# A change to a kernel

A Trainium2 kernel in Tile for eight cores. Each change is traced through the code before it is run; then its result is given, and at the end why.

## The inputs

From the reference program:

~~~python
kernel_name = 'mk_adj_resnorm_d2_adj_r2_614c04'
~~~

The reference program's inputs, by name, type and shape, before any split over the cores:

~~~text
x: bfloat16 [8, 1024, 128]
adj: bfloat16 [1024, 1024]
L0_gnn_Theta1: bfloat16 [640, 128]
L0_gnn_bias: bfloat16 [128]
L1_gnn_W: bfloat16 [128, 128]
L1_gnn_a_src: bfloat16 [128, 1]
L1_gnn_a_dst: bfloat16 [128, 1]
~~~

## The kernel

This version passes the check below.

~~~python
import concourse.bass as bass
import concourse.tile as tile
from concourse import mybir
from concourse.masks import make_identity
F32 = mybir.dt.float32
BF = mybir.dt.bfloat16
ALU = mybir.AluOpType
ACT = mybir.ActivationFunctionType
ENG = mybir.EngineType
P = 128
T = 8
N = 1024
PARTS = [(0, 4), (4, 8)]
def input_shard_spec():
    return {"x": (("core_a", "core_b", "hbm"), None, None)}
def kernel(tc, ins, outs):
    nc = tc.nc
    x, adj = ins["x"], ins["adj"]
    theta, bias = ins["L0_gnn_Theta1"], ins["L0_gnn_bias"]
    W, a_src, a_dst = ins["L1_gnn_W"], ins["L1_gnn_a_src"], ins["L1_gnn_a_dst"]
    out = outs[0]
    mm = nc.tensor.matmul
    with (
        tc.tile_pool(name="c", bufs=1) as c,
        tc.tile_pool(name="w", bufs=3) as wk,
        tc.tile_pool(name="pt", bufs=2, space=bass.MemoryType.PSUM) as pt,
        tc.tile_pool(name="pm", bufs=6, space=bass.MemoryType.PSUM) as pm,
        tc.manual_schedule(engines={ENG.PE, ENG.DVE, ENG.Activation}),
    ):
        xn = c.tile([P, T, P], BF, name="xn")
        nc.sync.dma_start(out=xn[:], in_=x[0].rearrange("(p t) f -> p t f", t=T))
        A = [c.tile([P, N], BF, name=f"A{t}") for t in range(T)]
        adjv = adj[:, :].rearrange("(p t) w -> p t w", t=T)
        for t in range(T):
            nc.sync.dma_start(out=A[t][:], in_=adjv[:, t, :])
        Wt = c.tile([P, P], BF, name="Wt")
        nc.scalar.dma_start(out=Wt[:], in_=W[:, :])
        av = c.tile([P, 2], BF, name="av")
        nc.scalar.dma_start(out=av[:, 0:1], in_=a_src[:, :])
        nc.scalar.dma_start(out=av[:, 1:2], in_=a_dst[:, :])
        th = c.tile([P, 5, P], BF, name="th")
        nc.scalar.dma_start(out=th[:], in_=theta[:, :].rearrange("(k f) o -> f k o", f=P))
        nc.scalar.preload_act_table_set("natural_log_exp_and_others")
        warm = c.tile([P, 512], BF, name="warm")
        nc.vector.memset(warm[:], 0.0)
        brow = c.tile([P, 4, P], BF, name="brow")
        nc.vector.memset(brow[:], 0.0)
        onr = c.tile([P, P], BF, name="onr")
        nc.vector.memset(onr[:], 0.0)
        nc.vector.memset(onr[0:1, :], 1.0)
        eps = c.tile([P, 1], F32, name="eps")
        nc.vector.memset(eps[:], 1e-5)
        ident = c.tile([P, P], BF, name="ident")
        make_identity(nc, ident[:])
        nid = c.tile([P, P], BF, name="nid")
        nc.gpsimd.tensor_scalar(nid[:], ident[:], -1.0, None, ALU.mult)
        cm = c.tile([P, P], BF, name="cm")
        nc.gpsimd.tensor_scalar(cm[:], ident[:], -1.0 / P, None, ALU.add)
        nc.gpsimd.dma_start(out=brow[0:1, :, :], in_=bias[:].unsqueeze(0).unsqueeze(0).to_broadcast([1, 4, P]))
        wps = pm.tile([P, 512], F32, name="wps", tag="m")
        for k in range(6):
            mm(wps[:], lhsT=warm[:, 0:P], rhs=warm[:], start=True, stop=True)
        Wx = c.tile([P, P], BF, name="Wx")
        wp = pt.tile([P, 2, P], F32, name="wp", tag="t")
        mm(wp[:, 0, :], lhsT=cm[:], rhs=Wt[:], start=True, stop=True)
        mm(wp[:, 1, :], lhsT=Wt[:], rhs=cm[:], start=True, stop=True)
        wT = c.tile([P, P], BF, name="wT")
        nc.vector.tensor_copy(wT[:], wp[:, 1, :])
        nc.vector.tensor_copy(Wx[:], wp[:, 0, :])
        wa = c.tile([P, 2], BF, name="wa")
        wa_ps = pt.tile([P, 2], F32, name="wa_ps", tag="t")
        mm(wa_ps[:], lhsT=wT[:], rhs=av[:], start=True, stop=True)
        nc.vector.tensor_copy(wa[:], wa_ps[:])
        t24 = c.tile([P, P], F32, name="t24")
        nc.gpsimd.tensor_add(t24[:], th[:, 2, :], th[:, 4, :])
        thA = c.tile([P, P], BF, name="thA")
        nc.gpsimd.tensor_sub(thA[:], th[:, 0, :], t24[:])
        thB = c.tile([P, P], BF, name="thB")
        nc.gpsimd.tensor_add(thB[:], th[:, 1, :], th[:, 3, :])
        thC = c.tile([P, P], BF, name="thC")
        nc.gpsimd.tensor_scalar(thC[:], t24[:], 2.0, None, ALU.mult)
        xT = c.tile([P, T, P], BF, name="xT")
        x1_ps = [pm.tile([P, 512], F32, name=f"x1_ps{h}", tag="m") for h in range(2)]
        z_ps = [pm.tile([P, 4, P], F32, name=f"z_ps{h}", tag="m") for h in range(2)]
        y_ps = [pm.tile([P, 4, P], F32, name=f"y_ps{h}", tag="m") for h in range(2)]
        mk = [c.tile([P, N], BF, name=f"mk{t}") for t in range(T)]
        mT = c.tile([P, T, T, P], BF, name="mT")
        def strided(tl, t):
            return tl[:].rearrange("p (q s) -> p q s", s=T)[:, :, t]
        def mask_tile(t):
            nc.vector.tensor_scalar(mk[t][:], A[t][:], 0.0, None, ALU.is_gt)
            nc.vector.tensor_tensor(strided(mk[t], t), strided(A[t], t), nid[:], ALU.is_gt)
        def mask_transpose(t):
            m_ps = pt.tile([P, T, P], BF, name="m_ps", tag="t")
            for s in range(T):
                nc.tensor.transpose(m_ps[:, s, :], strided(mk[t], s), ident[:])
            if t in (1, 4, 7):
                nc.vector.tensor_copy(mT[:, :, t, :], m_ps[:])
            else:
                nc.scalar.copy(mT[:, :, t, :], m_ps[:])
        for t in range(T):
            for h in range(2):
                mm(x1_ps[h][:], lhsT=xn[:, t, :], rhs=A[t][:, h * 512:(h + 1) * 512], start=(t == 0), stop=(t == T - 1))
            mask_tile(t)
            if t == 0:
                xT_ps = pt.tile([P, T, P], BF, name="xT_ps", tag="t")
                for k in range(T):
                    nc.tensor.transpose(xT_ps[:, k, :], xn[:, k, :], ident[:])
                nc.scalar.copy(xT[:], xT_ps[:])
            else:
                if t == 5:
                    for h in range(2):
                        mm(z_ps[h][:], lhsT=onr[:], rhs=brow[:], start=True, stop=False, skip_group_check=True)
                        for k in range(4):
                            mm(z_ps[h][:, k, :], lhsT=xT[:, h * 4 + k, :], rhs=thA[:], start=False, stop=False, skip_group_check=True)
                            mm(y_ps[h][:, k, :], lhsT=xT[:, h * 4 + k, :], rhs=thB[:], start=(k == 0), stop=False, skip_group_check=True)
                mask_transpose(t - 1)
        x1 = c.tile([P, T, P], BF, name="x1")
        for h in range(2):
            src = x1_ps[h][:].rearrange("f (p t) -> f t p", t=T)
            dst = x1[:, :, h * 64:(h + 1) * 64]
            if h == 0:
                nc.scalar.copy(dst, src)
            else:
                nc.vector.tensor_copy(dst, src)
        mask_transpose(T - 1)
        y = c.tile([P, T, P], BF, name="y")
        for t in range(T):
            mm(y_ps[t // 4][:, t % 4, :], lhsT=x1[:, t, :], rhs=thC[:], start=False, stop=True, skip_group_check=True)
        nc.scalar.copy(y[:, 0:4, :], y_ps[0][:])
        nc.vector.tensor_copy(y[:, 4:8, :], y_ps[1][:])
        r = c.tile([P, T, P], BF, name="r")
        rT = c.tile([P, T, P], BF, name="rT")
        xp = c.tile([P, T, P], BF, name="xp")
        R = c.tile([P, T, P], BF, name="R")
        hv = c.tile([P, T, P + 1], BF, name="hv")
        q = c.tile([P, T], F32, name="q")
        v = c.tile([P, T], F32, name="v")
        vr = c.tile([P, T], F32, name="vr")
        rs = c.tile([P, T], F32, name="rs")
        nm = c.tile([P, T], F32, name="nm")
        Rc = c.tile([P, T], BF, name="Rc")
        ee = c.tile([P, T, 2], F32, name="ee")
        def hop2(h, s0, s1):
            for s in range(s0, s1):
                for k in range(4):
                    mm(z_ps[h][:, k, :], lhsT=strided(A[s], h * 4 + k), rhs=y[:, s, :], start=False, stop=(s == T - 1), skip_group_check=True)
        def stats(src, nt, rs_ap, nm_ap):
            st = wk.tile([P, nt, 6], F32, name="st", tag="st")
            mv = wk.tile([P, nt, 2], F32, name="mv", tag="mv")
            for k in range(nt):
                nc.vector.bn_stats(st[:, k, :], src(k))
            for k in range(nt):
                nc.vector.bn_aggr(mv[:, k, :], st[:, k, :])
            nc.scalar.activation(rs_ap, mv[:, :, 1], ACT.Ln, bias=eps[:])
            nc.scalar.activation(rs_ap, rs_ap, ACT.Exp, scale=-0.5)
            nc.vector.scalar_tensor_tensor(nm_ap, mv[:, :, 0], -1.0, rs_ap, ALU.mult, ALU.mult)
        def ln1_a(h):
            hs = slice(h * 4, h * 4 + 4)
            nc.vector.scalar_tensor_tensor(r[:, hs, :], z_ps[h][:], 0.0, xn[:, hs, :], ALU.max, ALU.add)
            tp = pt.tile([P, 4, P], BF, name="tp", tag="t")
            for k in range(4):
                nc.tensor.transpose(tp[:, k, :], r[:, h * 4 + k, :], ident[:])
            nc.scalar.copy(rT[:, hs, :], tp[:])
            stats(lambda k: r[:, h * 4 + k, :], 4, rs[:, hs], nm[:, hs])
        def ln1_b(h):
            hs = slice(h * 4, h * 4 + 4)
            e_ps = pt.tile([P, 4, 2], F32, name="e_ps", tag="t")
            for k in range(4):
                mm(e_ps[:, k, :], lhsT=rT[:, h * 4 + k, :], rhs=wa[:], start=True, stop=True)
            nc.vector.tensor_tensor(ee[:, hs, :], e_ps[:], rs[:, hs].unsqueeze(2).to_broadcast([P, 4, 2]), ALU.mult)
            nc.scalar.activation(Rc[:, hs], ee[:, hs, 0], ACT.Exp, scale=0.8)
            nc.scalar.activation(q[:, hs], ee[:, hs, 1], ACT.Exp, scale=-0.8)
            nc.scalar.activation(v[:, hs], ee[:, hs, 1], ACT.Exp)
            R_ps = pm.tile([P, 4, P], F32, name="R_ps", tag="m")
            for k in range(4):
                mm(R_ps[:, k, :], lhsT=Rc[:, h * 4 + k:h * 4 + k + 1].to_broadcast([P, P]), rhs=ident[:], start=True, stop=True)
            h_ps = pm.tile([P, 4, P], F32, name="h_ps", tag="m")
            for k in range(4):
                mm(h_ps[:, k, :], lhsT=rT[:, h * 4 + k, :], rhs=Wx[:], start=True, stop=True)
            nc.scalar.copy(R[:, hs, :], R_ps[:])
            nc.vector.tensor_tensor(vr[:, hs], v[:, hs], rs[:, hs], ALU.mult)
            nc.vector.tensor_copy(hv[:, hs, P:P + 1], v[:, hs].unsqueeze(2))
            for k in range(4):
                t = h * 4 + k
                nc.scalar.activation(hv[:, t, 0:P], h_ps[:, k, :], ACT.Copy, scale=vr[:, t:t + 1])
            for k in range(4):
                t = h * 4 + k
                nc.gpsimd.tensor_scalar(xp[:, t, :], r[:, t, :], rs[:, t:t + 1], nm[:, t:t + 1], ALU.mult, ALU.add)
        hop2(0, 0, 8)
        hop2(1, 0, 4)
        ln1_a(0)
        hop2(1, 4, 8)
        ln1_a(1)
        ln1_b(0)
        ln1_b(1)
        def attend(i0, i1):
            nt = i1 - i0
            nb = (nt + 2) // 3
            at = [pm.tile([P, 3, P + 1], F32, name="at_ps", tag="m") for _ in range(nb)]
            for s in range(T):
                pr = wk.tile([P, nt, P], BF, name="pr", tag="pr")
                nc.vector.tensor_scalar(pr[:], R[:, i0:i1, :], q[:, s:s + 1], None, ALU.max)
                pp = wk.tile([P, nt, P], BF, name="pp", tag="pp")
                nc.vector.tensor_tensor(pp[:], pr[:], mT[:, s, i0:i1, :], ALU.mult)
                for k in range(nt):
                    mm(at[k // 3][:, k % 3, :], lhsT=pp[:, k, :], rhs=hv[:, s, :], start=(s == 0 and k % 3 == 0), stop=(s == T - 1), skip_group_check=True)
            return at
        def epilogue(part, i0, i1, at):
            nt = i1 - i0
            rd = wk.tile([P, nt], F32, name="rd", tag="rd")
            for b in range(len(at)):
                w = min(3, nt - 3 * b)
                nc.vector.reciprocal(rd[:, 3 * b:3 * b + w], at[b][:, 0:w, P])
            E = wk.tile([P, nt, P], BF, name="E", tag="E")
            G = wk.tile([P, nt, P], BF, name="G", tag="G")
            for k in range(nt):
                nc.scalar.activation(E[:, k, :], at[k // 3][:, k % 3, 0:P], ACT.Exp, scale=rd[:, k:k + 1])
                nc.scalar.activation(G[:, k, :], at[k // 3][:, k % 3, 0:P], ACT.Relu, scale=rd[:, k:k + 1])
            nc.vector.tensor_scalar(E[:], E[:], 1.0, None, ALU.min)
            r2 = pm.tile([P, nt, P], F32, name="r2", tag="m")
            mm(r2[:], lhsT=ident[:], rhs=xp[:, i0:i1, :], start=True, stop=False)
            mm(r2[:], lhsT=ident[:], rhs=G[:], start=False, stop=False)
            mm(r2[:], lhsT=ident[:], rhs=E[:], start=False, stop=True)
            rs2 = wk.tile([P, nt], F32, name="rs2", tag="rs2")
            nm2 = wk.tile([P, nt], F32, name="nm2", tag="nm2")
            stats(lambda k: r2[:, k, :], nt, rs2[:], nm2[:])
            ot = c.tile([P, nt, P], BF, name=f"ot{part}")
            for k in range(nt):
                if k % 2 == 0:
                    nc.vector.tensor_scalar(ot[:, k, :], r2[:, k, :], rs2[:, k:k + 1], nm2[:, k:k + 1], ALU.mult, ALU.add)
                else:
                    nc.scalar.activation(ot[:, k, :], r2[:, k, :], ACT.Identity, scale=rs2[:, k:k + 1], bias=nm2[:, k:k + 1])
            every = c.tile([P, 8, nt, P], BF, name=f"every{part}")
            with tc.collective(replica_groups=[list(range(8))], shared_outs=[every[:]], sems=1) as cc:
                (recv,) = cc.sems
                inc = cc.remote_dma_broadcast_einops(every[:], ot[:], remote_sem=recv, repeat="R p t f -> S p R t f")
                cc.wait_inc(recv, inc, acquire=[every[:]])
            ov = out[:, :, :].rearrange("b (p t) f -> p b t f", t=T)
            for b in range(2):
                nc.sync.dma_start(out=ov[:, 4 * b:4 * b + 4, i0:i1, :], in_=every[:, 4 * b:4 * b + 4, :, :])
        ats = []
        for (i0, i1) in PARTS:
            ats.append(attend(i0, i1))
        for part, (i0, i1) in enumerate(PARTS):
            epilogue(part, i0, i1, ats[part])
~~~

## The check

Each version is built for the chip and then run in the instruction-level simulator with its race detector on. The run must end, and the outputs must be finite and agree with the reference within bounds. A version can fail by a data race, a semaphore race, a deadlock, NaN or inf, wrong values, a read of memory that it has not written, or a refusal by the build. The simulator fills memory that was never written with NaN and refuses most reads of bytes that still belong to an earlier tile. Tile gives a tile its slot at its first write; tiles of one tag take their slots in the order in which the code first writes them, while other ready work may be reordered; a deadlock over slots is found when the kernel is built.

## Change 1, to the kernel above

~~~diff
--- before.py
+++ after.py
@@ -10,7 +10,76 @@
 P = 128
 T = 8
 N = 1024
-PARTS = [(0, 4), (4, 8)]
+PARTS = [(0, 3), (3, 6), (6, 8)]
+VERBOSE = True
+ACT_S = [(5, 6, 7), (1, 3, 5, 7), (1, 3, 5, 7)]
+class Plan:
+    LAT = 0.14
+    def __init__(self, banks):
+        self.ops, self.names, self.banks = [], {}, banks
+    def op(self, name, eng, dur, fn, deps=(), uses=(), at=0.0):
+        assert name not in self.names, name
+        alts = {eng: dur} if isinstance(eng, str) else eng
+        self.names[name] = len(self.ops)
+        self.ops.append([name, alts, fn, tuple(deps), tuple(uses), at])
+    def run(self, held, start):
+        ops, names, lat = self.ops, self.names, self.LAT
+        n = len(ops)
+        succ = [[] for _ in ops]
+        for i, o in enumerate(ops):
+            for d in o[3]:
+                succ[names[d]].append(i)
+        prio = [0.0] * n
+        seen, topo = set(), []
+        def visit(i):
+            if i in seen:
+                return
+            seen.add(i)
+            for j in succ[i]:
+                visit(j)
+            topo.append(i)
+        for i in range(n):
+            visit(i)
+        for i in topo:
+            prio[i] = min(ops[i][1].values()) + max([prio[j] + lat for j in succ[i]], default=0.0)
+        users = {}
+        for i, o in enumerate(ops):
+            for k in o[4]:
+                users.setdefault(k, []).append(i)
+        end, when = {}, []
+        free = dict.fromkeys("PAVG", start)
+        live = {k: None for k in held}
+        bank_free = [start] * (self.banks - len(held))
+        left = set(range(n))
+        while left:
+            cand = []
+            for i in left:
+                name, alts, fn, deps, uses, at = ops[i]
+                if any(names[d] not in end for d in deps):
+                    continue
+                t = max([at] + [end[names[d]] + lat for d in deps])
+                need = [k for k in uses if k not in live]
+                if len(need) > len(bank_free):
+                    continue
+                if need:
+                    t = max([t] + sorted(bank_free)[:len(need)])
+                e, f, b = min((max(t, free[e]) + d, e, max(t, free[e])) for e, d in alts.items())
+                cand.append((b, i, e, f))
+            first = min(x[0] for x in cand)
+            b, i, f, e = max((x for x in cand if x[0] <= first + 0.06), key=lambda x: prio[x[1]])
+            name, alts, fn, deps, uses, at = ops[i]
+            for k in uses:
+                if k not in live:
+                    live[k] = None
+                    bank_free.remove(min(bank_free))
+            free[e] = f
+            end[i] = f
+            left.discard(i)
+            when.append((b, len(when), i, e))
+            for k in uses:
+                if all(j in end for j in users[k]):
+                    bank_free.append(max(end[j] for j in users[k]) + lat)
+        return [(b, ops[i][0], ops[i][2], e, end[i]) for b, _, i, e in sorted(when)]
 def input_shard_spec():
     return {"x": (("core_a", "core_b", "hbm"), None, None)}
 def kernel(tc, ins, outs):
@@ -22,13 +91,15 @@
     mm = nc.tensor.matmul
     with (
         tc.tile_pool(name="c", bufs=1) as c,
-        tc.tile_pool(name="w", bufs=3) as wk,
-        tc.tile_pool(name="pt", bufs=2, space=bass.MemoryType.PSUM) as pt,
-        tc.tile_pool(name="pm", bufs=6, space=bass.MemoryType.PSUM) as pm,
-        tc.manual_schedule(engines={ENG.PE, ENG.DVE, ENG.Activation}),
+        tc.tile_pool(name="w", bufs=4) as wk,
+        tc.tile_pool(name="pm", bufs=7, space=bass.MemoryType.PSUM) as pm,
+        tc.tile_pool(name="pd", bufs=1, space=bass.MemoryType.PSUM) as pd,
+        tc.manual_schedule(engines={ENG.PE, ENG.DVE, ENG.Activation, ENG.Pool}),
     ):
         xn = c.tile([P, T, P], BF, name="xn")
         nc.sync.dma_start(out=xn[:], in_=x[0].rearrange("(p t) f -> p t f", t=T))
+        th = c.tile([P, 5, P], BF, name="th")
+        nc.sync.dma_start(out=th[:], in_=theta[:, :].rearrange("(k f) o -> f k o", f=P))
         A = [c.tile([P, N], BF, name=f"A{t}") for t in range(T)]
         adjv = adj[:, :].rearrange("(p t) w -> p t w", t=T)
         for t in range(T):
@@ -38,8 +109,6 @@
         av = c.tile([P, 2], BF, name="av")
         nc.scalar.dma_start(out=av[:, 0:1], in_=a_src[:, :])
         nc.scalar.dma_start(out=av[:, 1:2], in_=a_dst[:, :])
-        th = c.tile([P, 5, P], BF, name="th")
-        nc.scalar.dma_start(out=th[:], in_=theta[:, :].rearrange("(k f) o -> f k o", f=P))
         nc.scalar.preload_act_table_set("natural_log_exp_and_others")
         warm = c.tile([P, 512], BF, name="warm")
         nc.vector.memset(warm[:], 0.0)
@@ -57,181 +126,266 @@
         cm = c.tile([P, P], BF, name="cm")
         nc.gpsimd.tensor_scalar(cm[:], ident[:], -1.0 / P, None, ALU.add)
         nc.gpsimd.dma_start(out=brow[0:1, :, :], in_=bias[:].unsqueeze(0).unsqueeze(0).to_broadcast([1, 4, P]))
-        wps = pm.tile([P, 512], F32, name="wps", tag="m")
-        for k in range(6):
-            mm(wps[:], lhsT=warm[:, 0:P], rhs=warm[:], start=True, stop=True)
-        Wx = c.tile([P, P], BF, name="Wx")
-        wp = pt.tile([P, 2, P], F32, name="wp", tag="t")
-        mm(wp[:, 0, :], lhsT=cm[:], rhs=Wt[:], start=True, stop=True)
-        mm(wp[:, 1, :], lhsT=Wt[:], rhs=cm[:], start=True, stop=True)
-        wT = c.tile([P, P], BF, name="wT")
-        nc.vector.tensor_copy(wT[:], wp[:, 1, :])
-        nc.vector.tensor_copy(Wx[:], wp[:, 0, :])
-        wa = c.tile([P, 2], BF, name="wa")
-        wa_ps = pt.tile([P, 2], F32, name="wa_ps", tag="t")
-        mm(wa_ps[:], lhsT=wT[:], rhs=av[:], start=True, stop=True)
-        nc.vector.tensor_copy(wa[:], wa_ps[:])
+        def keep_warm(n):
+            wps = pd.tile([P, 512], F32, name="wps", tag="d")
+            for _ in range(n):
+                mm(wps[:], lhsT=warm[:, 0:P], rhs=warm[:], start=True, stop=True)
+        keep_warm(5)
         t24 = c.tile([P, P], F32, name="t24")
-        nc.gpsimd.tensor_add(t24[:], th[:, 2, :], th[:, 4, :])
         thA = c.tile([P, P], BF, name="thA")
-        nc.gpsimd.tensor_sub(thA[:], th[:, 0, :], t24[:])
         thB = c.tile([P, P], BF, name="thB")
+        thC = c.tile([P, P], BF, name="thC")
         nc.gpsimd.tensor_add(thB[:], th[:, 1, :], th[:, 3, :])
-        thC = c.tile([P, P], BF, name="thC")
-        nc.gpsimd.tensor_scalar(thC[:], t24[:], 2.0, None, ALU.mult)
         xT = c.tile([P, T, P], BF, name="xT")
-        x1_ps = [pm.tile([P, 512], F32, name=f"x1_ps{h}", tag="m") for h in range(2)]
-        z_ps = [pm.tile([P, 4, P], F32, name=f"z_ps{h}", tag="m") for h in range(2)]
-        y_ps = [pm.tile([P, 4, P], F32, name=f"y_ps{h}", tag="m") for h in range(2)]
+        u = c.tile([P, T, P], BF, name="u")
+        y = c.tile([P, T, P], BF, name="y")
         mk = [c.tile([P, N], BF, name=f"mk{t}") for t in range(T)]
         mT = c.tile([P, T, T, P], BF, name="mT")
+        ps = {}
+        def bank(key, shape, dt=F32):
+            ps[key] = pm.tile(shape, dt, name=key, tag="m")
+            return ps[key]
         def strided(tl, t):
             return tl[:].rearrange("p (q s) -> p q s", s=T)[:, :, t]
-        def mask_tile(t):
-            nc.vector.tensor_scalar(mk[t][:], A[t][:], 0.0, None, ALU.is_gt)
-            nc.vector.tensor_tensor(strided(mk[t], t), strided(A[t], t), nid[:], ALU.is_gt)
-        def mask_transpose(t):
-            m_ps = pt.tile([P, T, P], BF, name="m_ps", tag="t")
-            for s in range(T):
-                nc.tensor.transpose(m_ps[:, s, :], strided(mk[t], s), ident[:])
-            if t in (1, 4, 7):
-                nc.vector.tensor_copy(mT[:, :, t, :], m_ps[:])
-            else:
-                nc.scalar.copy(mT[:, :, t, :], m_ps[:])
-        for t in range(T):
-            for h in range(2):
-                mm(x1_ps[h][:], lhsT=xn[:, t, :], rhs=A[t][:, h * 512:(h + 1) * 512], start=(t == 0), stop=(t == T - 1))
-            mask_tile(t)
-            if t == 0:
-                xT_ps = pt.tile([P, T, P], BF, name="xT_ps", tag="t")
-                for k in range(T):
-                    nc.tensor.transpose(xT_ps[:, k, :], xn[:, k, :], ident[:])
-                nc.scalar.copy(xT[:], xT_ps[:])
-            else:
-                if t == 5:
-                    for h in range(2):
-                        mm(z_ps[h][:], lhsT=onr[:], rhs=brow[:], start=True, stop=False, skip_group_check=True)
-                        for k in range(4):
-                            mm(z_ps[h][:, k, :], lhsT=xT[:, h * 4 + k, :], rhs=thA[:], start=False, stop=False, skip_group_check=True)
-                            mm(y_ps[h][:, k, :], lhsT=xT[:, h * 4 + k, :], rhs=thB[:], start=(k == 0), stop=False, skip_group_check=True)
-                mask_transpose(t - 1)
-        x1 = c.tile([P, T, P], BF, name="x1")
-        for h in range(2):
-            src = x1_ps[h][:].rearrange("f (p t) -> f t p", t=T)
-            dst = x1[:, :, h * 64:(h + 1) * 64]
-            if h == 0:
+        def half(h):
+            return slice(h * 4, h * 4 + 4)
+        def copy(e, dst, src):
+            if e == "A":
                 nc.scalar.copy(dst, src)
             else:
                 nc.vector.tensor_copy(dst, src)
-        mask_transpose(T - 1)
-        y = c.tile([P, T, P], BF, name="y")
-        for t in range(T):
-            mm(y_ps[t // 4][:, t % 4, :], lhsT=x1[:, t, :], rhs=thC[:], start=False, stop=True, skip_group_check=True)
-        nc.scalar.copy(y[:, 0:4, :], y_ps[0][:])
-        nc.vector.tensor_copy(y[:, 4:8, :], y_ps[1][:])
+        for h in range(2):
+            xt = bank(f"xT{h}", [P, 4, P], BF)
+            for k in range(4):
+                nc.tensor.transpose(xt[:, k, :], xn[:, h * 4 + k, :], ident[:])
+            copy("AV"[h], xT[:, half(h), :], xt[:])
+        nc.vector.tensor_add(t24[:], th[:, 2, :], th[:, 4, :])
+        nc.vector.tensor_scalar(thC[:], t24[:], 2.0, None, ALU.mult)
+        nc.gpsimd.tensor_sub(thA[:], th[:, 0, :], t24[:])
+        Wx = c.tile([P, P], BF, name="Wx")
+        wT = c.tile([P, P], BF, name="wT")
+        wa = c.tile([P, 2], BF, name="wa")
+        wp = bank("wp", [P, 2, P])
+        keep_warm(1)
+        mm(wp[:, 0, :], lhsT=cm[:], rhs=Wt[:], start=True, stop=True)
+        mm(wp[:, 1, :], lhsT=Wt[:], rhs=cm[:], start=True, stop=True)
+        keep_warm(1)
+        for h in range(2):
+            up = bank(f"u{h}", [P, 4, P])
+            for k in range(4):
+                mm(up[:, k, :], lhsT=xT[:, h * 4 + k, :], rhs=thC[:], start=(k == 0), stop=True, skip_group_check=True)
+            copy("AV"[h], u[:, half(h), :], up[:])
+        nc.scalar.copy(wT[:], wp[:, 1, :])
+        nc.scalar.copy(Wx[:], wp[:, 0, :])
+        for h in range(2):
+            yp = bank(f"y{h}", [P, 4, P])
+            for k in range(4):
+                mm(yp[:, k, :], lhsT=xT[:, h * 4 + k, :], rhs=thB[:], start=(k == 0), stop=False, skip_group_check=True)
+        for h in range(2):
+            zp = bank(f"z{h}", [P, 4, P])
+            mm(zp[:], lhsT=onr[:], rhs=brow[:], start=True, stop=False, skip_group_check=True)
         r = c.tile([P, T, P], BF, name="r")
         rT = c.tile([P, T, P], BF, name="rT")
         xp = c.tile([P, T, P], BF, name="xp")
         R = c.tile([P, T, P], BF, name="R")
+        dR = c.tile([P, T, P], BF, name="dR")
         hv = c.tile([P, T, P + 1], BF, name="hv")
+        chv = c.tile([P, T, P + 1], BF, name="chv")
         q = c.tile([P, T], F32, name="q")
         v = c.tile([P, T], F32, name="v")
         vr = c.tile([P, T], F32, name="vr")
+        cq = c.tile([P, T], F32, name="cq")
+        nb = c.tile([P, T], F32, name="nb")
         rs = c.tile([P, T], F32, name="rs")
-        nm = c.tile([P, T], F32, name="nm")
         Rc = c.tile([P, T], BF, name="Rc")
+        Rf = c.tile([P, T], F32, name="Rf")
         ee = c.tile([P, T, 2], F32, name="ee")
-        def hop2(h, s0, s1):
-            for s in range(s0, s1):
-                for k in range(4):
-                    mm(z_ps[h][:, k, :], lhsT=strided(A[s], h * 4 + k), rhs=y[:, s, :], start=False, stop=(s == T - 1), skip_group_check=True)
-        def stats(src, nt, rs_ap, nm_ap):
+        plan = Plan(7)
+        op = plan.op
+        MM = 0.06
+        def hop(dst, rhs, h, s):
+            for k in range(4):
+                mm(ps[f"{dst}{h}"][:, k, :], lhsT=strided(A[s], h * 4 + k), rhs=rhs[:, s, :], start=False, stop=(s == T - 1), skip_group_check=True)
+        def mask_gt(t):
+            nc.vector.tensor_scalar(mk[t][:], A[t][:], 0.0, None, ALU.is_gt)
+        def mask_diag(t):
+            nc.vector.tensor_tensor(strided(mk[t], t), strided(A[t], t), nid[:], ALU.is_gt)
+        def mask_tr(t, g):
+            mp = bank(f"m{t}{g}", [P, 4, P], BF)
+            for k in range(4):
+                nc.tensor.transpose(mp[:, k, :], strided(mk[t], g * 4 + k), ident[:])
+        def mask_ev(e, t, g):
+            copy(e, mT[:, half(g), t, :], ps[f"m{t}{g}"][:])
+        def zinit(h):
+            for k in range(4):
+                mm(ps[f"z{h}"][:, k, :], lhsT=xT[:, h * 4 + k, :], rhs=thA[:], start=False, stop=False, skip_group_check=True)
+        def wa_mm():
+            mm(bank("wa", [P, 2])[:], lhsT=wT[:], rhs=av[:], start=True, stop=True)
+        for s in range(T):
+            arr = 13.35 + 0.794 * s
+            for h in range(2):
+                op(f"hop1_{h}{s}", "P", 4 * MM, lambda e, h=h, s=s: hop("y", u, h, s), [f"hop1_{h}{s - 1}"] if s else [], [f"y{h}"], at=arr)
+            op(f"mg{s}", "V", 0.335, lambda e, s=s: mask_gt(s), at=arr)
+            op(f"md{s}", "V", 0.2, lambda e, s=s: mask_diag(s), [f"mg{s}"])
+            for g in range(2):
+                op(f"mt{s}{g}", "P", 4 * MM, lambda e, s=s, g=g: mask_tr(s, g), [f"md{s}"], [f"m{s}{g}"])
+                op(f"mT{s}{g}", {"A": 0.478, "V": 0.331}, None, lambda e, s=s, g=g: mask_ev(e, s, g), [f"mt{s}{g}"], [f"m{s}{g}"])
+        op("wa", "P", 0.05, lambda e: wa_mm(), [], ["wa"], at=15.0)
+        op("wac", "V", 0.07, lambda e: nc.vector.tensor_copy(wa[:], ps["wa"][:]), ["wa"], ["wa"])
+        for h in range(2):
+            op(f"zi{h}", "P", 4 * MM, lambda e, h=h: zinit(h), [], [f"z{h}"], at=14.5)
+            op(f"yv{h}", {"A": 0.478, "V": 0.598}, None, lambda e, h=h: copy(e, y[:, half(h), :], ps[f"y{h}"][:]), [f"hop1_{h}7"], [f"y{h}"])
+            for s in range(T):
+                op(f"hop2_{h}{s}", "P", 4 * MM, lambda e, h=h, s=s: hop("z", y, h, s), [f"yv{s // 4}", f"hop2_{h}{s - 1}" if s else f"zi{h}"], [f"z{h}"])
+        def stats(src, nt):
             st = wk.tile([P, nt, 6], F32, name="st", tag="st")
             mv = wk.tile([P, nt, 2], F32, name="mv", tag="mv")
             for k in range(nt):
                 nc.vector.bn_stats(st[:, k, :], src(k))
             for k in range(nt):
                 nc.vector.bn_aggr(mv[:, k, :], st[:, k, :])
-            nc.scalar.activation(rs_ap, mv[:, :, 1], ACT.Ln, bias=eps[:])
-            nc.scalar.activation(rs_ap, rs_ap, ACT.Exp, scale=-0.5)
-            nc.vector.scalar_tensor_tensor(nm_ap, mv[:, :, 0], -1.0, rs_ap, ALU.mult, ALU.mult)
-        def ln1_a(h):
-            hs = slice(h * 4, h * 4 + 4)
-            nc.vector.scalar_tensor_tensor(r[:, hs, :], z_ps[h][:], 0.0, xn[:, hs, :], ALU.max, ALU.add)
-            tp = pt.tile([P, 4, P], BF, name="tp", tag="t")
+            return mv
+        def rstd(dst, mv):
+            nc.scalar.activation(dst, mv[:, :, 1], ACT.Ln, bias=eps[:])
+            nc.scalar.activation(dst, dst, ACT.Exp, scale=-0.5)
+        mvs = {}
+        def f_r(h):
+            nc.vector.scalar_tensor_tensor(r[:, half(h), :], ps[f"z{h}"][:], 0.0, xn[:, half(h), :], ALU.max, ALU.add)
+        def f_t(h):
+            tp = bank(f"tp{h}", [P, 4, P], BF)
             for k in range(4):
                 nc.tensor.transpose(tp[:, k, :], r[:, h * 4 + k, :], ident[:])
-            nc.scalar.copy(rT[:, hs, :], tp[:])
-            stats(lambda k: r[:, h * 4 + k, :], 4, rs[:, hs], nm[:, hs])
-        def ln1_b(h):
-            hs = slice(h * 4, h * 4 + 4)
-            e_ps = pt.tile([P, 4, 2], F32, name="e_ps", tag="t")
-            for k in range(4):
-                mm(e_ps[:, k, :], lhsT=rT[:, h * 4 + k, :], rhs=wa[:], start=True, stop=True)
-            nc.vector.tensor_tensor(ee[:, hs, :], e_ps[:], rs[:, hs].unsqueeze(2).to_broadcast([P, 4, 2]), ALU.mult)
-            nc.scalar.activation(Rc[:, hs], ee[:, hs, 0], ACT.Exp, scale=0.8)
-            nc.scalar.activation(q[:, hs], ee[:, hs, 1], ACT.Exp, scale=-0.8)
-            nc.scalar.activation(v[:, hs], ee[:, hs, 1], ACT.Exp)
-            R_ps = pm.tile([P, 4, P], F32, name="R_ps", tag="m")
-            for k in range(4):
-                mm(R_ps[:, k, :], lhsT=Rc[:, h * 4 + k:h * 4 + k + 1].to_broadcast([P, P]), rhs=ident[:], start=True, stop=True)
-            h_ps = pm.tile([P, 4, P], F32, name="h_ps", tag="m")
-            for k in range(4):
-                mm(h_ps[:, k, :], lhsT=rT[:, h * 4 + k, :], rhs=Wx[:], start=True, stop=True)
-            nc.scalar.copy(R[:, hs, :], R_ps[:])
-            nc.vector.tensor_tensor(vr[:, hs], v[:, hs], rs[:, hs], ALU.mult)
-            nc.vector.tensor_copy(hv[:, hs, P:P + 1], v[:, hs].unsqueeze(2))
-            for k in range(4):
-                t = h * 4 + k
-                nc.scalar.activation(hv[:, t, 0:P], h_ps[:, k, :], ACT.Copy, scale=vr[:, t:t + 1])
-            for k in range(4):
-                t = h * 4 + k
-                nc.gpsimd.tensor_scalar(xp[:, t, :], r[:, t, :], rs[:, t:t + 1], nm[:, t:t + 1], ALU.mult, ALU.add)
-        hop2(0, 0, 8)
-        hop2(1, 0, 4)
-        ln1_a(0)
-        hop2(1, 4, 8)
-        ln1_a(1)
-        ln1_b(0)
-        ln1_b(1)
-        def attend(i0, i1):
+        def f_st(h):
+            mvs[h] = stats(lambda k: r[:, h * 4 + k, :], 4)
+        def f_e(h):
+            ep = bank(f"e{h}", [P, 4, 2])
+            for k in range(4):
+                mm(ep[:, k, :], lhsT=rT[:, h * 4 + k, :], rhs=wa[:], start=True, stop=True)
+        def f_h(h):
+            hp = bank(f"h{h}", [P, 4, P])
+            for k in range(4):
+                mm(hp[:, k, :], lhsT=rT[:, h * 4 + k, :], rhs=Wx[:], start=True, stop=True)
+        def f_ee(h):
+            nc.vector.tensor_tensor(ee[:, half(h), :], ps[f"e{h}"][:], rs[:, half(h)].unsqueeze(2).to_broadcast([P, 4, 2]), ALU.mult)
+        def f_R(h):
+            rp = bank(f"R{h}", [P, 4, P])
+            for k in range(4):
+                mm(rp[:, k, :], lhsT=Rc[:, h * 4 + k:h * 4 + k + 1].to_broadcast([P, P]), rhs=ident[:], start=True, stop=True)
+        def f_rec(h):
+            with nc.allow_low_precision(reason="bf16 matmul operand"):
+                nc.vector.reciprocal(hv[:, half(h), P:P + 1], rs[:, half(h)].unsqueeze(2))
+        for h in range(2):
+            hs = half(h)
+            op(f"r{h}", "V", 0.602, lambda e, h=h: f_r(h), [f"hop2_{h}7"], [f"z{h}"])
+            op(f"t{h}", "P", 4 * MM, lambda e, h=h: f_t(h), [f"r{h}"], [f"tp{h}"])
+            op(f"rT{h}", {"A": 0.478, "V": 0.331}, None, lambda e, h=h: copy(e, rT[:, half(h), :], ps[f"tp{h}"][:]), [f"t{h}"], [f"tp{h}"])
+            op(f"st{h}", "V", 1.1, lambda e, h=h: f_st(h), [f"r{h}"])
+            op(f"ln{h}", "A", 0.45, lambda e, h=h: rstd(rs[:, half(h)], mvs[h]), [f"st{h}"])
+            op(f"e{h}", "P", 0.1, lambda e, h=h: f_e(h), [f"rT{h}", "wac"], [f"e{h}"])
+            op(f"h{h}", "P", 4 * MM, lambda e, h=h: f_h(h), [f"rT{h}"], [f"h{h}"])
+            op(f"ee{h}", "V", 0.077, lambda e, h=h: f_ee(h), [f"ln{h}", f"e{h}"], [f"e{h}"])
+            op(f"xR{h}", "A", 0.097, lambda e, hs=hs: nc.scalar.activation(Rc[:, hs], ee[:, hs, 0], ACT.Exp, scale=0.8), [f"ee{h}"])
+            op(f"xv{h}", "A", 0.097, lambda e, hs=hs: nc.scalar.activation(v[:, hs], ee[:, hs, 1], ACT.Exp), [f"ee{h}"])
+            op(f"xq{h}", "A", 0.097, lambda e, hs=hs: nc.scalar.activation(q[:, hs], ee[:, hs, 1], ACT.Exp, scale=-0.8), [f"ee{h}"])
+            op(f"Rb{h}", "P", 4 * MM, lambda e, h=h: f_R(h), [f"xR{h}"], [f"R{h}"])
+            op(f"Rv{h}", {"A": 0.478, "V": 0.598}, None, lambda e, h=h: copy(e, R[:, half(h), :], ps[f"R{h}"][:]), [f"Rb{h}"], [f"R{h}"])
+            op(f"hv{h}", {"A": 0.478, "V": 0.598}, None, lambda e, h=h: copy(e, hv[:, half(h), 0:P], ps[f"h{h}"][:]), [f"h{h}"], [f"h{h}"])
+            op(f"rec{h}", "V", 0.094, lambda e, h=h: f_rec(h), [f"ln{h}"])
+            op(f"vr{h}", "V", 0.073, lambda e, hs=hs: nc.vector.tensor_tensor(vr[:, hs], v[:, hs], rs[:, hs], ALU.mult), [f"xv{h}"])
+            op(f"rf{h}", "V", 0.071, lambda e, hs=hs: nc.vector.tensor_copy(Rf[:, hs], Rc[:, hs]), [f"xR{h}"])
+            op(f"cq{h}", "V", 0.073, lambda e, hs=hs: nc.vector.tensor_tensor(cq[:, hs], q[:, hs], vr[:, hs], ALU.mult), [f"xq{h}", f"vr{h}"])
+            op(f"nb{h}", "V", 0.071, lambda e, hs=hs: nc.vector.tensor_scalar(nb[:, hs], cq[:, hs], -1.0, None, ALU.mult), [f"cq{h}"])
+        for t in range(T):
+            h = t // 4
+            if any(t in a for a in ACT_S):
+                op(f"c{t}", "G", 0.577, lambda e, t=t: nc.gpsimd.tensor_scalar(chv[:, t, :], hv[:, t, :], cq[:, t:t + 1], None, ALU.mult), [f"cq{h}", f"hv{h}", f"rec{h}"])
+            op(f"d{t}", "V", 0.163, lambda e, t=t: nc.vector.tensor_scalar(dR[:, t, :], ident[:], Rf[:, t:t + 1], None, ALU.mult), [f"rf{h}"])
+            op(f"x{t}", "G", 0.574, lambda e, t=t: nc.gpsimd.tensor_scalar(xp[:, t, :], r[:, t, :], rs[:, t:t + 1], None, ALU.mult), [f"ln{h}"])
+        tmp = {}
+        count = {}
+        def attn(p, lt, rhs, total):
+            i0, i1 = PARTS[p]
+            n = count.get(p, 0)
+            if n == 0:
+                bank(f"at{p}", [P, 3, P + 1])
+            count[p] = n + 1
+            for k in range(i1 - i0):
+                mm(ps[f"at{p}"][:, k, :], lhsT=lt(k), rhs=rhs, start=(n == 0 and k == 0), stop=(n == total - 1), skip_group_check=True)
+        def f_max(p, s):
+            i0, i1 = PARTS[p]
+            pr = tmp["pr", p, s] = c.tile([P, i1 - i0, P], BF, name=f"pr{p}_{s}")
+            nc.vector.tensor_scalar(pr[:], R[:, i0:i1, :], q[:, s:s + 1], vr[:, s:s + 1], ALU.max, ALU.mult)
+        def f_mul(p, s):
+            i0, i1 = PARTS[p]
+            pp = tmp["pp", p, s] = c.tile([P, i1 - i0, P], BF, name=f"pp{p}_{s}")
+            nc.vector.tensor_tensor(pp[:], tmp["pr", p, s][:], mT[:, s, i0:i1, :], ALU.mult)
+        def f_cR(p, s):
+            i0, i1 = PARTS[p]
+            cp = bank(f"c{p}{s}", [P, i1 - i0, P])
+            for k in range(i1 - i0):
+                mm(cp[:, k, :], lhsT=strided(mk[i0 + k], s), rhs=dR[:, i0 + k, :], start=True, stop=True)
+        def f_ca(p, s):
+            i0, i1 = PARTS[p]
+            pp = tmp["pp", p, s] = c.tile([P, i1 - i0, P], BF, name=f"pa{p}_{s}")
+            nc.scalar.activation(pp[:], ps[f"c{p}{s}"][:], ACT.Relu, scale=vr[:, s:s + 1], bias=nb[:, s:s + 1])
+        def f_g(p):
+            i0, i1 = PARTS[p]
             nt = i1 - i0
-            nb = (nt + 2) // 3
-            at = [pm.tile([P, 3, P + 1], F32, name="at_ps", tag="m") for _ in range(nb)]
-            for s in range(T):
-                pr = wk.tile([P, nt, P], BF, name="pr", tag="pr")
-                nc.vector.tensor_scalar(pr[:], R[:, i0:i1, :], q[:, s:s + 1], None, ALU.max)
-                pp = wk.tile([P, nt, P], BF, name="pp", tag="pp")
-                nc.vector.tensor_tensor(pp[:], pr[:], mT[:, s, i0:i1, :], ALU.mult)
-                for k in range(nt):
-                    mm(at[k // 3][:, k % 3, :], lhsT=pp[:, k, :], rhs=hv[:, s, :], start=(s == 0 and k % 3 == 0), stop=(s == T - 1), skip_group_check=True)
-            return at
-        def epilogue(part, i0, i1, at):
-            nt = i1 - i0
-            rd = wk.tile([P, nt], F32, name="rd", tag="rd")
-            for b in range(len(at)):
-                w = min(3, nt - 3 * b)
-                nc.vector.reciprocal(rd[:, 3 * b:3 * b + w], at[b][:, 0:w, P])
-            E = wk.tile([P, nt, P], BF, name="E", tag="E")
-            G = wk.tile([P, nt, P], BF, name="G", tag="G")
-            for k in range(nt):
-                nc.scalar.activation(E[:, k, :], at[k // 3][:, k % 3, 0:P], ACT.Exp, scale=rd[:, k:k + 1])
-                nc.scalar.activation(G[:, k, :], at[k // 3][:, k % 3, 0:P], ACT.Relu, scale=rd[:, k:k + 1])
+            at = ps[f"at{p}"]
+            rd = c.tile([P, nt], F32, name=f"rd{p}")
+            nc.vector.reciprocal(rd[:], at[:, 0:nt, P])
+            g = tmp["g", p] = c.tile([P, nt, P], BF, name=f"g{p}")
+            nc.vector.tensor_tensor(g[:], at[:, 0:nt, 0:P], rd[:].unsqueeze(2).to_broadcast([P, nt, P]), ALU.mult)
+        def f_E(p):
+            i0, i1 = PARTS[p]
+            E = tmp["E", p] = c.tile([P, i1 - i0, P], BF, name=f"E{p}")
+            nc.scalar.activation(E[:], tmp["g", p][:], ACT.Exp)
+        def f_G(p):
+            i0, i1 = PARTS[p]
+            G = tmp["G", p] = c.tile([P, i1 - i0, P], BF, name=f"G{p}")
+            nc.vector.tensor_scalar(G[:], tmp["g", p][:], 0.0, None, ALU.max)
+        def f_m(p):
+            E = tmp["E", p]
             nc.vector.tensor_scalar(E[:], E[:], 1.0, None, ALU.min)
-            r2 = pm.tile([P, nt, P], F32, name="r2", tag="m")
-            mm(r2[:], lhsT=ident[:], rhs=xp[:, i0:i1, :], start=True, stop=False)
-            mm(r2[:], lhsT=ident[:], rhs=G[:], start=False, stop=False)
-            mm(r2[:], lhsT=ident[:], rhs=E[:], start=False, stop=True)
-            rs2 = wk.tile([P, nt], F32, name="rs2", tag="rs2")
-            nm2 = wk.tile([P, nt], F32, name="nm2", tag="nm2")
-            stats(lambda k: r2[:, k, :], nt, rs2[:], nm2[:])
-            ot = c.tile([P, nt, P], BF, name=f"ot{part}")
-            for k in range(nt):
-                if k % 2 == 0:
-                    nc.vector.tensor_scalar(ot[:, k, :], r2[:, k, :], rs2[:, k:k + 1], nm2[:, k:k + 1], ALU.mult, ALU.add)
+        def cut(p):
+            i0, i1 = PARTS[p]
+            na = (i1 - i0 + 1) // 2
+            return ((0, na), (na, i1 - i0))
+        def f_r2a(p):
+            i0, i1 = PARTS[p]
+            for b, (k0, k1) in enumerate(cut(p)):
+                r2 = bank(f"r2{p}{b}", [P, k1 - k0, P])
+                mm(r2[:], lhsT=ident[:], rhs=xp[:, i0 + k0:i0 + k1, :], start=True, stop=False)
+                mm(r2[:], lhsT=ident[:], rhs=tmp["G", p][:, k0:k1, :], start=False, stop=False)
+        def f_r2b(p):
+            for b, (k0, k1) in enumerate(cut(p)):
+                mm(ps[f"r2{p}{b}"][:], lhsT=ident[:], rhs=tmp["E", p][:, k0:k1, :], start=False, stop=True)
+        def r2_at(p, k):
+            b = 0 if k < cut(p)[0][1] else 1
+            return ps[f"r2{p}{b}"][:, k - cut(p)[b][0], :]
+        def f_st2(p):
+            i0, i1 = PARTS[p]
+            tmp["mv", p] = stats(lambda k: r2_at(p, k), i1 - i0)
+        def f_ln2(p):
+            i0, i1 = PARTS[p]
+            tmp["rs", p] = c.tile([P, i1 - i0], F32, name=f"rs2{p}")
+            rstd(tmp["rs", p][:], tmp["mv", p])
+        def f_nm(p):
+            i0, i1 = PARTS[p]
+            tmp["nm", p] = c.tile([P, i1 - i0], F32, name=f"nm2{p}")
+            nc.vector.scalar_tensor_tensor(tmp["nm", p][:], tmp["mv", p][:, :, 0], -1.0, tmp["rs", p][:], ALU.mult, ALU.mult)
+            tmp["ot", p] = c.tile([P, i1 - i0, P], BF, name=f"ot{p}")
+        def f_ot(e, p, b):
+            ot, rs2, nm2 = tmp["ot", p], tmp["rs", p], tmp["nm", p]
+            for k in range(*cut(p)[b]):
+                if e == "A":
+                    nc.scalar.activation(ot[:, k, :], r2_at(p, k), ACT.Identity, scale=rs2[:, k:k + 1], bias=nm2[:, k:k + 1])
                 else:
-                    nc.scalar.activation(ot[:, k, :], r2[:, k, :], ACT.Identity, scale=rs2[:, k:k + 1], bias=nm2[:, k:k + 1])
-            every = c.tile([P, 8, nt, P], BF, name=f"every{part}")
+                    nc.vector.tensor_scalar(ot[:, k, :], r2_at(p, k), rs2[:, k:k + 1], nm2[:, k:k + 1], ALU.mult, ALU.add)
+        def f_send(p):
+            i0, i1 = PARTS[p]
+            ot = tmp["ot", p]
+            every = c.tile([P, 8, i1 - i0, P], BF, name=f"every{p}")
             with tc.collective(replica_groups=[list(range(8))], shared_outs=[every[:]], sems=1) as cc:
                 (recv,) = cc.sems
                 inc = cc.remote_dma_broadcast_einops(every[:], ot[:], remote_sem=recv, repeat="R p t f -> S p R t f")
@@ -239,8 +393,47 @@
             ov = out[:, :, :].rearrange("b (p t) f -> p b t f", t=T)
             for b in range(2):
                 nc.sync.dma_start(out=ov[:, 4 * b:4 * b + 4, i0:i1, :], in_=every[:, 4 * b:4 * b + 4, :, :])
-        ats = []
-        for (i0, i1) in PARTS:
-            ats.append(attend(i0, i1))
-        for part, (i0, i1) in enumerate(PARTS):
-            epilogue(part, i0, i1, ats[part])
+        for p, (i0, i1) in enumerate(PARTS):
+            nt = i1 - i0
+            w = nt * P
+            act = ACT_S[p]
+            total = T + len(act)
+            hs_i = sorted({t // 4 for t in range(i0, i1)})
+            adds = []
+            for s in range(T):
+                h, g = s // 4, s // 4
+                mts = [f"mT{t}{g}" for t in range(i0, i1)]
+                if s in act:
+                    op(f"cR{p}{s}", "P", nt * MM, lambda e, p=p, s=s: f_cR(p, s), [f"d{t}" for t in range(i0, i1)] + [f"md{t}" for t in range(i0, i1)], [f"c{p}{s}"])
+                    op(f"ca{p}{s}", "A", 0.24 + w * 0.00083, lambda e, p=p, s=s: f_ca(p, s), [f"cR{p}{s}", f"nb{h}"], [f"c{p}{s}"])
+                    op(f"at{p}{s}", "P", nt * MM, lambda e, p=p, s=s, n=total: attn(p, lambda k: tmp["pp", p, s][:, k, :], hv[:, s, :], n), [f"ca{p}{s}", f"hv{h}", f"rec{h}"], [f"at{p}"])
+                    op(f"co{p}{s}", "P", nt * MM, lambda e, p=p, s=s, i0=i0, n=total: attn(p, lambda k: mT[:, s, i0 + k, :], chv[:, s, :], n), [f"c{s}"] + mts, [f"at{p}"])
+                    adds += [f"at{p}{s}", f"co{p}{s}"]
+                else:
+                    op(f"mx{p}{s}", "V", 0.19 + w * 0.00026, lambda e, p=p, s=s: f_max(p, s), [f"Rv{x}" for x in hs_i] + [f"vr{h}", f"xq{h}"])
+                    op(f"ml{p}{s}", "V", 0.07 + w * 0.00052, lambda e, p=p, s=s: f_mul(p, s), [f"mx{p}{s}"] + mts)
+                    op(f"at{p}{s}", "P", nt * MM, lambda e, p=p, s=s, n=total: attn(p, lambda k: tmp["pp", p, s][:, k, :], hv[:, s, :], n), [f"ml{p}{s}", f"hv{h}", f"rec{h}"], [f"at{p}"])
+                    adds.append(f"at{p}{s}")
+            r2k = [f"r2{p}0", f"r2{p}1"]
+            op(f"g{p}", "V", 0.28 + w * 0.00098, lambda e, p=p: f_g(p), adds, [f"at{p}"])
+            op(f"E{p}", "A", 0.095 + w * 0.00083, lambda e, p=p: f_E(p), [f"g{p}"])
+            op(f"G{p}", "V", 0.067 + w * 0.00026, lambda e, p=p: f_G(p), [f"g{p}"])
+            op(f"m{p}", "V", 0.067 + w * 0.00026, lambda e, p=p: f_m(p), [f"E{p}"])
+            op(f"r2a{p}", "P", 4 * nt * MM / 2, lambda e, p=p: f_r2a(p), [f"G{p}"] + [f"x{t}" for t in range(i0, i1)], r2k)
+            op(f"r2b{p}", "P", nt * MM, lambda e, p=p: f_r2b(p), [f"m{p}", f"r2a{p}"], r2k)
+            op(f"st2{p}", "V", 0.275 * nt, lambda e, p=p: f_st2(p), [f"r2b{p}"], r2k)
+            op(f"ln2{p}", "A", 0.45, lambda e, p=p: f_ln2(p), [f"st2{p}"])
+            op(f"nm{p}", "V", 0.07, lambda e, p=p: f_nm(p), [f"ln2{p}"])
+            for b in range(2):
+                n = cut(p)[b][1] - cut(p)[b][0]
+                op(f"ot{p}{b}", {"A": 0.344 * n, "V": 0.319 * n}, None, lambda e, p=p, b=b: f_ot(e, p, b), [f"nm{p}"], [r2k[b]])
+            op(f"send{p}", "G", 0.9, lambda e, p=p: f_send(p), [f"ot{p}0", f"ot{p}1"])
+        busy = 14.9
+        for b, name, fn, e, end in plan.run(["y0", "y1", "z0", "z1"], 14.9):
+            if e == "P":
+                if b - busy > 0.6:
+                    keep_warm(int((b - busy - 0.2) / 0.3))
+                busy = end
+            fn(e)
+            if VERBOSE:
+                print(f"{b:8.2f} {end:8.2f} {e} {name}")
~~~

### Trace

1. The diff in order.
 - Constants: `PARTS` becomes three parts, with `ACT_S` and a list scheduler `Plan` that emits ops in a computed order.
 - Pools: `wk` bufs 4; PSUM is now `pm` (7 slots, tag "m") plus `pd` (1, tag "d"); Pool joins `manual_schedule`; `th` loads on the sync queue.
 - Setup: `xT`, `thC`, `u`, `wT`, `Wx`, and opening matmuls for y0, y1, z0, z1.
 - Graph hop: `hop` with `u` replaces `x1`.
 - LN1: `nm` disappears; `hv` holds unscaled h and 1/rs; new `dR`, `chv`, `cq`, `nb`, `Rf`.
 - Attention: two routes, DVE (`f_max`, `f_mul`) and ACT (`f_cR`, `f_ca`) plus a correction.
 - Epilogue: `r2` is cut into two banks; three collectives replace two.
 - Driver: loop over `plan.run`, with `keep_warm` fillers.

2. PSUM size. 7 + 1 slots equal the 8 banks the Trainium skill's PSUM page gives. Largest tiles: [P,4,P] F32 is 2048 B; [P,3,129] F32 is 1548 B; `m` tiles in BF are 1024 B. Each fits one bank.

3. Before the plan, tag "m" order is xT0, xT1, wp, u0, u1, y0, y1, z0, z1. Does z0, the eighth, wait on something later? xT0's only reader is the `copy("AV"[h], ...)` emitted before the u matmuls, so its slot frees. z1 takes xT1's. wp is freed by the two `nc.scalar.copy` calls and u0/u1 by theirs, all emitted before the plan. Four tiles stay live, matching `held`.

4. Does `Plan.run` emit any op before its producer? The tuple is `(begin, i, end, engine)`, unpacked as `b, i, f, e`, so `end[i] = f` is an end time. An op begins at or after `end + lat` of every dep, and output is sorted by begin. Producers precede consumers in the code. Python names such as `tmp["pp", p, s]` therefore exist when read.

5. Can the order overfill seven slots? Three tokens start free. A new key takes `min(bank_free)`, with begin at or after that time; for two keys, `sorted(bank_free)[:2]` is covered by the max. A token returns at the last user's end plus 0.14. Every user of the old tile is thus emitted before the first write of the next one holding that token. Live tiles never exceed seven in emission order, so no slot cycle arises from in-order engines.

6. Could the planner run out, leaving `cand` empty and `min` raising? Worst holding before half 1 finishes: `co11`/`co21` need only `c1` and masks, so at0, at1 and at2 may all be live; `cR05`, `cR06`, `cR07` need only half-0 `d` and masks and hold three until `nb1`; z1 is the seventh. `r1` takes no bank and frees z1. Then tp1 uses that bank and frees on `rT1`; h1 frees on `hv1`; e1 frees on `ee1`, which needs only `ln1`. After `ee1`, `nb1` takes no bank, so the c banks drain. A `m` tile frees itself through `mT`. The single remaining bank suffices. Later `r2a` needs two together; at0 being released by `g0` and the drained c banks give them.

7. Accumulation groups. The skill's PSUM page says a starting matmul clears bits over the whole bank. For y, only k=0 starts; for z, one bias matmul covers all columns. For at{p}, `start=(n == 0 and k == 0)` is on the first call emitted, whichever route it is. Total for p=0 is 8+3=11: five DVE calls, three ACT, three corrections, which is 11. For p=1 and p=2, 4+4+4=12. The last call has n == total-1. Other tiles starting sit in other banks.

8. Hop algebra. `hop("y", u, ...)` gives y = x·thB + Aᵀ(x·thC), the old (Aᵀx)·thC regrouped. z then adds Aᵀy over s=0..7, with `yv{s // 4}` ahead of each. At s=0 z follows `zi{h}`, at s=4 it needs yv1, at s=7 it stops. Equal.

9. Attention algebra. Old: max(R,q)·mask times h·v·rs, denominator column v. New DVE route: `ALU.max, ALU.mult` by q and vr, against h and 1/rs; vr/rs = v. Same. ACT route: `strided(mk[i0 + k], s)` transposed times diag(R) gives masked R; relu(vr·mask·R − vr·q) is vr·relu(R−q) on edges and zero off them since vr·q is positive. The correction adds mask·q·vr·hv through `chv`, whose columns include P. Sum is vr·max(R,q). Needed chv slices 1,3,5,6,7 are those written under `any(t in a ...)`.

10. Is the missing `nm` a value fault? `xp` now keeps rs·mean, a constant along each row's features. The second layer norm subtracts the row mean, and `Wx` and `wa` are centred through `cm`, so it cancels.

11. Writers before readers. `hv[:, :, P]` comes from `rec{h}`, a dep of `at` and `c{t}`; `nb{h}` precedes `ca`; `d{t}` follows `rf{h}`; `wa` precedes `e` through "wac". In the first trip `mx00` needs Rv0, vr0, xq0; in the middle one `mx12` needs Rv0 and Rv1 because part 1 spans tiles 3 to 5; `cR27` needs d6, d7, md6, md7. All bytes are written under those names. The BF reciprocal sits inside `allow_low_precision`.

12. Same-bank reads by two engines. `ot{p}0` and `ot{p}1` may run on ACT and DVE together. `cut` puts k=0,1 and k=2 (or 0 and 1) in separate banks, so no collision. `st2` precedes both through ln2 and nm.

13. Operand legality. Pool's `chv` and `xp` touch SBUF only. `f_g` has one PSUM input, `at`, with `rd` in SBUF. Pointer scalars q, vr, cq, Rf are all F32. ACT scale and bias are [P,1] F32.

14. `wk` tags st and mv: five tiles each over four slots. The fifth follows `ln0`, the first mv's last reader. SBUF use (about 25 KiB of pr/pp, 16 KiB of `every`, masks as before) comes to a total near 130 KiB, well below 208.

15. Pool order and the collectives. `send0` waits on peers' data; could later Pool work be needed by a peer's send0? All cores emit the same deterministic order, and everything before send0 is local. `ot{p}0` and `ot{p}1` precede each send, and each has its own `every` and semaphore. How the builder expands the collective on a manually ordered Pool is not printed.

16. Forecast: the changed algebra agrees and emission order respects data and slots. The riskiest new access is the reuse of seven "m" slots under the planned order; `t = max([t] + sorted(bank_free)[:len(need)])` with the begin sort closes it. A pass is expected.

Verdict before the run: it passes the check (chance of passing: 82 in 100).

### Result

The version passed the check.

## Why change 1 passed

A near version deadlocked:

~~~text
concourse.bass_interp.DeadlockException: Deadlock detected!
Tile pr_628 (needed by I-629, InstTensorScalarPtr from kernel.py::317) is waiting for a slot of tag 'pr' (without tag= or offset=, a tile's tag is its name) of pool 'w' (bufs=4); all of that tag's slots are held by pr_602, pr_611, pr_617, pr_626.
Tile pa_653 (needed by I-654, InstActivation from kernel.py::330) is waiting for a slot of tag 'pa' (without tag= or offset=, a tile's tag is its name) of pool 'w' (bufs=4); all of that tag's slots are held by pa_604, pa_619, pa_630, pa_641.
If the tiles on a line above must be live at the same time, raise bufs= for their tag or give some of them another tag.
[cut]
~~~

From that version to this one (the hunks that bear on the fault; 2 others are left out):

~~~diff
--- before.py
+++ after.py
@@ -314,9 +314,9 @@
         def f_max(p, s):
             i0, i1 = PARTS[p]
-            pr = tmp["pr", p, s] = wk.tile([P, i1 - i0, P], BF, name="pr", tag="pr")
+            pr = tmp["pr", p, s] = c.tile([P, i1 - i0, P], BF, name=f"pr{p}_{s}")
             nc.vector.tensor_scalar(pr[:], R[:, i0:i1, :], q[:, s:s + 1], vr[:, s:s + 1], ALU.max, ALU.mult)
         def f_mul(p, s):
             i0, i1 = PARTS[p]
-            pp = tmp["pp", p, s] = wk.tile([P, i1 - i0, P], BF, name="pp", tag="pp")
+            pp = tmp["pp", p, s] = c.tile([P, i1 - i0, P], BF, name=f"pp{p}_{s}")
             nc.vector.tensor_tensor(pp[:], tmp["pr", p, s][:], mT[:, s, i0:i1, :], ALU.mult)
         def f_cR(p, s):
@@ -327,5 +327,5 @@
         def f_ca(p, s):
             i0, i1 = PARTS[p]
-            pp = tmp["pp", p, s] = wk.tile([P, i1 - i0, P], BF, name="pa", tag="pa")
+            pp = tmp["pp", p, s] = c.tile([P, i1 - i0, P], BF, name=f"pa{p}_{s}")
             nc.scalar.activation(pp[:], ps[f"c{p}{s}"][:], ACT.Relu, scale=vr[:, s:s + 1], bias=nb[:, s:s + 1])
         def f_g(p):
~~~

The weak place is SBUF slots, which the planner does not count. `Plan.run` reserves only the keys in `uses`, and every `uses` key is a PSUM bank. `mx{p}{s}` and `ml{p}{s}` list none, and `ca{p}{s}` lists only its PSUM bank `c{p}{s}`, so it may emit many maxima before the multiplies that read them.

The passing version keeps this harmless with `name=f"pr{p}_{s}"`, `pp{p}_{s}` and `pa{p}_{s}` in pool `c`. A tile without a tag uses its name as tag, so each of the 13 pr, 13 pp and 11 pa tiles, written by one op each, has its own slot and never waits. They cost 25344 bytes per partition.

In the near version these were tags "pr", "pp" and "pa" in `wk` with four slots. The message names exactly that: `pr_628` waits with four pr tiles held, and `pa_653` waits with four pa tiles held. A pr slot is freed by `f_mul` on DVE, a pa slot by an attention matmul on PE. Likely the freeing instructions stood behind the waiting ones in the fixed engine orders; the message is cut and does not name them.

The deciding rule comes from the message: tiles of one tag share `bufs` slots. That deadlock arises in the build, so no program results. A run on a chip: not run.

The trace in hindsight. No step reached the deciding point. Step 5 closes the PSUM slots, which the planner counts; step 14 checks tags st and mv and counts the bytes of "pr/pp", but never says that separate names in `c` remove the slot wait the planner ignores. Its st and mv argument holds: a fifth stats op depends on sums that need both halves' `ln`.

Step 15, "`send0` waits on peers' data": false. `cc.wait_inc` executes nothing there and holds no engine; later uses of `every`, the output DMAs, wait. The same step leaves the collective's expansion as not printed.

The pass settles for the simulator steps 6 and 9, the bank supply and the attention algebra.

To carry over. When a kernel's order comes from a planner, list which pools it counts; for every shared tag it does not count, check that each slot's last reader is emitted before the tile that reuses the slot, or that each tile has its own tag (its own name, without `tag=`).
